# A change to a kernel

A Trainium2 kernel in raw Bass. Each change is traced through the code before it is run; then its result is given, and at the end why.

## The inputs

From the reference program:

~~~python
kernel_name = 'mk_prb_d1_jaxref_r8_a4b6ab'
~~~

The reference program's inputs, by name, type and shape:

~~~text
L0_attn_hidden_states: float32 [4, 256, 256]
L0_attn_w_qkv: float32 [256, 8192]
L0_attn_w_z: float32 [256, 4096]
L0_attn_w_b: float32 [256, 32]
L0_attn_w_a: float32 [256, 32]
L0_attn_w_out: float32 [4096, 256]
L0_attn_conv_w: float32 [8192, 4]
L0_attn_dt_bias: float32 [32]
L0_attn_A_log: float32 [32]
L0_attn_norm_weight: float32 [128]
L0_ffn_router_w: float32 [256, 8]
L0_ffn_w1: float32 [8, 256, 1024]
L0_ffn_w2: float32 [8, 512, 256]
L0_ffn_w_gate: float32 [256, 1024]
L0_ffn_w_up: float32 [256, 1024]
L0_ffn_w_down: float32 [1024, 256]
~~~

## The kernel

This version passes the check below. Parts that the changes do not touch are left out, as marked.

~~~python
from contextlib import ExitStack
import concourse.bass as bass
from concourse import mybir
F32 = mybir.dt.float32
F32R = mybir.dt.float32r
I32 = mybir.dt.int32
U32 = mybir.dt.uint32
ALU = mybir.AluOpType
ACT = mybir.ActivationFunctionType
P = 128
B, S, D = 4, 256, 256
T = B * S
NT = T // P
KD = D // P
HK, HV = 16, 32
REP = HV // HK
E, F = 8, 512
ES = 1024 // F
EA = E + ES
FJ = F // P
KS = 4
NBLK = 2 + 2 * REP
BH = B * REP
NM = BH * 2
C32, C64 = 32, 64
EC = 384
EPS_L2 = 1e-6
EPS_RMS = 1e-6
EPS_LN = 1e-5
LOG1P = 15
def at_least(eng, sem, per_group, group, count):
    value = group * per_group + count
    if isinstance(value, int) and value <= 0:
        return
    eng.wait_ge(sem, value)
def build(nc, x, w_heads, w_out, w_b, w_a, dt_bias, A_log, norm_w, router_w, w_up, w_down, out):
    n_dram = nc.dram_tensor("n_scratch", (4, REP * B * 3, C32, C32), F32).ap()
    r_dram = nc.dram_tensor("r_scratch", (4, 2 * REP * B, C32, C32), F32).ap()
    rt_dram = nc.dram_tensor("rt_scratch", (4, 2 * REP * B, C32, C32), F32).ap()
    eg_dram = nc.dram_tensor("eg_scratch", (HK, REP * B * EC), F32).ap()
    with ExitStack() as ctx:
        def sb(name, shape, dt=F32, where=ctx):
            return where.enter_context(nc.sbuf_tensor(name, shape, dt))
        def sem(name, where=ctx):
            return where.enter_context(nc.semaphore(name))
# ... lines 46 to 64 left out
        NB = 2 * T // P + E - 1
        xs_dram = nc.dram_tensor("xs_scratch", (NB * P, D), F32).ap()
        ys_dram = nc.dram_tensor("ys_scratch", (NB * P, D), F32).ap()
        with ExitStack() as c2:
# ... lines 69 to 116 left out
            pg = [c2.enter_context(nc.psum_tensor(f"pg{i}", [P, 512], F32)) for i in range(2)]
            pu = [c2.enter_context(nc.psum_tensor(f"pu{i}", [P, 512], F32)) for i in range(2)]
            pd = [c2.enter_context(nc.psum_tensor(f"pd{i}", [P, 512], F32)) for i in range(2)]
            px = [c2.enter_context(nc.psum_tensor(f"px{i}", [P, 512], F32)) for i in range(2)]
# ... lines 121 to 156 left out
            DVE_XN, ACT_STD = 2 * NT + 4, 1
            ACT_XT, ACT_XHI = ACT_STD + 4, ACT_STD + 8
            N_LO = DVE_XN + 4
            SHARED = [(s, j, half) for s in range(ES) for half in range(2) for j in range(FJ)]
            NS = len(SHARED)
            ROUTED = 16 + 2 * NT
            N_ABS, N_SP = 2, 17
            with nc.Block() as block:
# ... lines 165 to 234 left out
                    def split(s):
                        gp.wait_ge(w_hi, s + 1)
                        if s:
                            gp.wait_ge(u_full, s * NS // ES)
                        gp.tensor_tensor(w1lo[:], w1a[:, E - ES + s], w1hi[:].bitcast(F32), ALU.subtract).then_inc(w_lo, 1)
# ... lines 240 to 253 left out
                    def hi(s):
                        a.wait_ge(shared_in[s], 32)
                        if s:
                            a.wait_ge(u_full, s * NS // ES)
                        a.copy(w1hi[:], w1a[:, E - ES + s]).then_inc(w_hi, 1)
# ... lines 259 to 292 left out
                    def turned(j):
                        a.wait_ge(ht_full, j + 1)
                        if j > 1:
                            a.wait_ge(y_full, j - 1)
                        a.copy(hbT[j % 2], pd[j % 2][:]).then_inc(ht_made, 1)
# ... lines 298 to 307 left out
                    def step(ins):
                        count[0] += 1
                        ins.then_inc(route, 1)
                        v.wait_ge(route, count[0])
# ... lines 312 to 352 left out
                    def soften(ins):
                        done[0] += 1
                        ins.then_inc(decay, 1)
                        v.wait_ge(decay, done[0])
# ... lines 357 to 383 left out
                    def add(n):
                        v.wait_ge(d_full, n + 1)
                        if n == 0:
                            v.wait_ge(acc_in, 1)
                        if n >= NT // 2:
                            v.wait_ge(d_added, n - NT // 2 + 1)
                        t = 2 * n % NT
                        v.tensor_tensor(acc[:, t:t + 2, :].rearrange("p t d -> p (t d)"), pd[n % 2][:],
                                        acc[:, t:t + 2, :].rearrange("p t d -> p (t d)"), ALU.add).then_inc(d_added, 1)
# ... lines 393 to 437 left out
                    def turned(j):
                        v.wait_ge(xt_full, j + 1)
                        if j > 1:
                            v.wait_ge(u_full, NS + j - 1)
                        v.tensor_copy(xsT[j % 2][:], px[0][:, 0:D].rearrange("p (k t) -> p k t", k=KD)).then_inc(xt_made, 1)
                    def result(j):
                        v.wait_ge(y_full, j + 1)
                        if j > 1:
                            v.wait_ge(ys_out[j % 2], 16 * (j // 2))
                        v.tensor_copy(yb[j % 2], px[1][:, 0:D]).then_inc(y_made, 1)
# ... lines 448 to 465 left out
                def _(te):
# ... lines 467 to 516 left out
                    def turn_rows(j):
                        te.wait_ge(xs_in[j % NT], 16 * (j // NT + 1))
                        if j:
                            te.wait_ge(xt_made, j)
                        else:
                            te.wait_ge(decay, 1)
                        for k in range(KD):
                            ins = te.transpose(px[0][:, k * P:(k + 1) * P], xn[:, j % NT, k * P:(k + 1) * P], ident)
                        ins.then_inc(xt_full, 1)
                    def block_up(j, e):
                        te.wait_ge(xt_made, j + 1)
                        for bank, f0, made, released in ((pg, 0, g_full, silu_done), (pu, F, u_full, h_made)):
                            te.wait_ge(released, NS + j - 1)
                            for k in range(KD):
                                ins = te.matmul(bank[j % 2][:], xsT[j % 2][:, k, :],
                                                w1a[:, bass.ds(e, 1), k, f0:f0 + F].rearrange("p o f -> p (o f)"),
                                                start=(k == 0), stop=(k == KD - 1))
                            ins.then_inc(made, 1)
                    def turn_hidden(j):
                        te.wait_ge(h_made, NS + j + 1)
                        if j > 1:
                            te.wait_ge(ht_made, j - 1)
                        else:
                            te.wait_ge(d_added, NT)
                        for i in range(FJ):
                            ins = te.transpose(pd[j % 2][:, i * P:(i + 1) * P], hb[j % 2][:, i * P:(i + 1) * P], ident)
                        ins.then_inc(ht_full, 1)
                    def block_down(j, e):
                        te.wait_ge(ht_made, j + 1)
                        if j:
                            te.wait_ge(y_made, j)
                        else:
                            te.wait_ge(route, ROUTED)
                        for i in range(FJ):
                            ins = te.matmul(px[1][:, 0:D], hbT[j % 2][:, i * P:(i + 1) * P],
                                            w2a[:, bass.ds(e, 1), i, :].rearrange("p o d -> p (o d)"),
                                            start=(i == 0), stop=(i == FJ - 1))
                        ins.then_inc(y_full, 1)
# ... lines 555 to 557 left out
                    te.matmul(pR[:, 0:NT * E], earlier[:], either[:], start=True, stop=True)
                    te.matmul(pR[:, NT * E:2 * NT * E], every[:], either[:], start=True, stop=True).then_inc(counted, 1)
                    for n in range(2, 8):
                        up(n)
# ... lines 562 to 583 left out
        with ExitStack() as c3:
# ... lines 585 to 598 left out
            sqe = [sb(f"sqe{i}", [P, NT], F32, c3) for i in range(2)]
            rk2 = sb("rk2", [P, NT], F32, c3)
            wneg = sb("wneg", [P, NT, REP], F32, c3)
            ssk = sb("ssk", [P, NT], F32, c3)
            nm = [sb(f"nm{i}", [P, BH, 2, EC], F32, c3) for i in range(2)]
            halves = [sb(f"halves{i}", [P, NM * C64], F32, c3) for i in range(2)]
            rb = halves[0][C64:P].rearrange("p (i c) -> p i c", c=C32)
            prod = halves[1][C64:P, 0:256]
            rbt = halves[1][C64:P].rearrange("p (i c) -> p i c", c=C32)
            t64 = halves[1][0:C64].rearrange("p (m t) -> p m t", t=C64)
            rf = sb("rf", [P, NM, P], F32, c3)
            zz = sb("zz", [P, NM, P], F32, c3)
            p2 = zz[C64:P, :, 0:C64]
            p1 = sb("p1", [P, NM, C32], F32, c3)
            tc2 = p1
# ... lines 614 to 619 left out
            pj = [c3.enter_context(nc.psum_tensor(f"pj{i}", [P, 2, S], F32)) for i in range(2)]
            pk1 = c3.enter_context(nc.psum_tensor("pk1", [P, 2, S], F32))
            pk2 = c3.enter_context(nc.psum_tensor("pk2", [P, 2, P], F32))
            ra = [c3.enter_context(nc.psum_tensor(f"ra{i}", [P, 512], F32)) for i in range(2)]
            rv = [c3.enter_context(nc.psum_tensor(f"rv{i}", [P, 512], F32)) for i in range(2)]
# ... lines 625 to 641 left out
            r_out = sem("inverse_blocks_out", c3)
            rb_in = sem("blocks_in", c3)
            elim = sem("elimination_step", c3)
# ... lines 645 to 651 left out
            o_sq = sem("output_squared", c3)
            f_step = sem("norm_factor_step", c3)
            f_root = sem("norm_factor_root", c3)
            acc_step = sem("acc_first_head", c3)
            init = sem("heads_init", c3)
            out_sem = sem("out_written", c3)
            NELIM = 2 * (C32 - 2) + 2
            ORDER = ("Z0 SO Z1 SQ Z2 K0 Z3 K1 P4 OUT0 K2 P5 OUT1 P6 OUT2 P7 OUT3 K3 LA1 OUT4 LA2 P0 OUT5 P1 LB1_0 LB1_1 LB2_0 OUT6 "
                     "LB2_1 OUT7 P2 U1_0 U1_1 N21_0 N21_1 U2_0 U2_1 VT0 O0 P3 O1 VT1 O2 VT2 O3 VT3").split()
            ORDER_A = ("SQ Z0 Z1 E0 E1 SO Z2 Z3 P4 W P5 SK S4 E2 S5 P6 P7 E3 LA1 S6 LA2 P0 S7 LB1_0 LB1_1 LB2_0 P1 LB2_1 S0 U1_0 U1_1 "
                       "S1 U2_0 U2_1 P2 VT0 O0 P3 O1 S2 VT1 O2 VT2 O3 S3 VT3").split()
            ORDER_V = ("D0 SO D1 SQ K0 D2 K1 OUT0 P4 OUT1 D3 P5 K2 OUT2 P6 OUT3 P7 K3 OUT4 P0 OUT5 OUT6 OUT7 P1 N21_0 N21_1 P2 O0 O1 "
                       "P3 O2 O3").split()
            RING_A = {"LA1": 1, "LA2": 1, "LB1": 2, "LB2": 2, "U1": 2, "U2": 2, "VT": 4}
            RING_V = {"SQ": 1, "N21": 2, "O": 4, "SO": 1, "OUT": 8}
            def kind(item):
                return item.split("_")[0] if "_" in item else (item if item in ("LA1", "LA2", "SQ", "SK", "SO", "W") else item.rstrip("0123456789"))
            EARLY = {"W", "P0", "P1", "P2", "P3", "S0", "S1", "S2", "S3"}
            FRONT = {"P", "S", "SQ", "SK", "K", "D", "E", "VT"}
            TAIL = {"SO", "OUT"}
            VTAIL = RING_V["SO"] + RING_V["OUT"]
            AFIRST, VFIRST = RING_A["VT"], RING_V["SQ"]
            APER, VPER = sum(RING_A.values()), sum(RING_V.values())
            class Iteration:
                def __init__(self, b, odd, order, early=True, front=True, back=True, tail=True, behind=None):
                    def present(order):
                        return [i for i in order if (early if i in EARLY else front if kind(i) in FRONT else
                                                    tail if kind(i) in TAIL else back)]
# ... lines 680 to 688 left out
                    def before(i):
                        if i < 0:
                            return 0, 0
                        v = VFIRST + VPER * i - (VTAIL if i else 0) - (RING_V["SQ"] if i == NG else 0)
                        return AFIRST + APER * i, v
# ... lines 694 to 702 left out
                def p(self, item):
                    return self.pbase + self.ppos[item] + 1
                def a(self, item):
                    return self.abase + self.apos[item] + 1
                def v(self, item):
                    return self.vbase + self.vpos[item] + 1
                def a_before(self, item):
                    if isinstance(self.b, int) and self.b <= 0:
                        return AFIRST if self.b == 0 and kind(item) in FRONT else 0
                    return AFIRST + APER * (self.b - 1) + FULL_A[item] + 1
                def v_before(self, item):
                    if isinstance(self.b, int) and self.b <= 0:
                        return VFIRST if self.b == 0 and kind(item) in FRONT else 0
                    return VFIRST - VTAIL + VPER * (self.b - 1) + FULL_V[item] + 1
            FULL_A = {i: n for n, i in enumerate([i for i in ORDER if kind(i) in RING_A])}
            FULL_V = {i: n for n, i in enumerate([i for i in ORDER if kind(i) in RING_V])}
            NG = HK
            PER_PIECES = 12
# ... lines 721 to 737 left out
            def number(item):
                return int(item.split("_")[1]) if "_" in item else int(item[len(kind(item)):])
            def piece(j):
                return (j % 2, j // 2) if j < 4 else (j // 2, j % 2)
            def piece_of(it, item):
                if kind(item) == "Z":
                    return it.b, it.odd, 8 + number(item)
                j = number(item)
                return (it.b + 2, it.odd, j) if j < 4 else (it.b + 1, 1 - it.odd, j)
            def col(half_):
                return slice(half_ * 512, (half_ + 1) * 512)
            block = c3.enter_context(nc.Block())
            @block.sync
            def _(sp):
                def load_weights(n):
                    at_least(sp, head_w_hi, 1, n, 0)
                    at_least(sp, head_w_lo, 2, n, 0)
                    sp.dma_start(wraw[:], w_heads[bass.ds(n, 1)].rearrange("o p f -> p (o f)")).then_inc(head_w_in, 16)
                def load_decays(n):
                    at_least(sp, nm_made, 16, n, 0)
                    sp.dma_start(eg[:].rearrange("p r b s -> p (r b s)"),
                                 eg_dram[bass.ds(n, 1), :].rearrange("o n -> (o n)").partition_broadcast(P)).then_inc(eg_in, 16)
                def load_w_out(n, it):
                    sp.wait_ge(v_free, it.v("OUT7"))
                    sp.dma_start(wo[:], w_out[bass.ds(n, 1)].rearrange("o p r d -> p (o r) d")).then_inc(wo_in, 16)
                def blocks_out(n, par):
                    at_least(sp, nm_made, 16, n, 16)
                    for q in range(4):
                        first = C32 * q
                        cols = nm[par][first:first + C32].rearrange("p m w e -> p (m w e)").rearrange("p (k s) -> p k s", s=S)
                        sp.dma_start(n_dram[q].rearrange("k i x -> i k x"), cols[:, :, first:first + C32]
                                     ).then_inc(blocks_out_sem, 16)
                    at_least(sp, blocks_out_sem, 64, n, 64)
                    at_least(sp, r_out, 32, n, 0)
                    for c in range(2):
                        sp.dma_start(rb[2 * NM * c:2 * NM * (c + 1)],
                                     n_dram.rearrange("q (m k) i x -> k q m (i x)", k=3)[c]).then_inc(rb_in, 16)
                def blocks_back(n, it):
                    if isinstance(n, int) and n == 0:
                        sp.wait_ge(init, 3)
                    sp.wait_ge(elim, NELIM * n + NELIM - 1)
                    for c in range(2):
                        sp.dma_start(r_dram[:, c * BH:(c + 1) * BH].rearrange("q m i x -> q m (i x)"),
                                     rb[2 * NM * c:2 * NM * (c + 1)]).then_inc(r_out, 16)
                    sp.wait_ge(elim, NELIM * n + NELIM)
                    for c in range(2):
                        sp.dma_start(rt_dram[:, c * BH:(c + 1) * BH].rearrange("q m i x -> q m (i x)"),
                                     rbt[2 * NM * c:2 * NM * (c + 1)]).then_inc(rt_out, 16)
                    sp.wait_ge(r_out, 32 * n + 32)
                    at_least(sp, a_full, 1, it.a_before("U2_1"), 0)
                    for q in range(4):
                        rows = slice(C32 * q, C32 * (q + 1))
                        src = r_dram[q].rearrange("m i c -> i m c")
                        sp.dma_start(rf[rows, :, C32 * q:C32 * (q + 1)], src).then_inc(back_in, 16)
                    sp.wait_ge(rt_out, 32 * n + 32)
                    for q, tile in enumerate((t64[0:C32, :, 0:C32], t64[C32:C64, :, C32:C64], tc2[C64:C64 + C32])):
                        sp.dma_start(tile, rt_dram[q].rearrange("m i c -> i m c")).then_inc(turned_in, 16)
                load_decays(0)
                sp.dma_start(wo[:], w_out[0]).then_inc(wo_in, 16)
                def run(it):
                    b = it.b
                    if "W" in it.items:
                        load_weights(b + 2)
                    if "LA1" in it.items:
                        blocks_back(b, it)
                    if "K3" in it.items:
                        blocks_out(b + 1, 1 - it.odd)
                        if "W" in it.items:
                            load_decays(b + 2)
                    if "OUT7" in it.vpos and "O3" in it.vpos:
                        load_w_out(b, it)
                    if "OUT7" in it.vpos and "O3" not in it.vpos:
                        out_v = out.rearrange("b (h p) d -> p (b h) d", p=P)
                        for t in range(0, NT, 4):
                            sp.wait_ge(v_free, it.v(f"OUT{t + 3}"))
                            sp.dma_start(out_v[:, t:t + 4, :], acc[:, t:t + 4, :]).then_inc(out_sem, 16)
                        sp.wait_ge(out_sem, 32)
                iterations(sp, run, ORDER_A + ORDER_V)
            @block.gpsimd
            def _(gp):
                def split_lo(n, par, it):
                    gp.wait_ge(head_w_in, 16 * n + 16)
                    if "Z3" in it.ppos:
                        gp.wait_ge(pj_full, it.p("Z3"))
                    at_least(gp, conv_step, 24, n, -24)
                    at_least(gp, elim, NELIM, n, -NELIM)
                    gp.tensor_copy(taps[par][:], wraw[:, KD * NBLK * P:].rearrange("p (c k) -> p c k", k=KS)).then_inc(head_w_lo, 1)
                    gp.wait_ge(head_w_hi, n + 1)
                    gp.tensor_tensor(wlo[par][:], wraw[:, 0:KD * NBLK * P].rearrange("p (k f) -> p k f", k=KD),
                                     whi[par][:].bitcast(F32), ALU.subtract).then_inc(head_w_lo, 1)
                def eliminate(n, it):
                    gp.wait_ge(rb_in, 32 * n + 32)
                    if "W" in it.items:
                        gp.wait_ge(head_w_lo, 2 * n + 4)
                    at_least(gp, rt_out, 32, n, 0)
                    gp.memset(rb.rearrange("p i c -> p (i c)")[:, 0:C32 * C32:C32 + 1], 1.0).then_inc(elim, 1)
                    count = 1
                    for t in range(C32 - 2, 0, -1):
                        w = C32 - 1 - t
                        tmp = prod[:, 0:t * w].rearrange("p (i c) -> p i c", c=w)
                        gp.wait_ge(elim, n * NELIM + count)
                        gp.tensor_tensor(tmp, rb[:, 0:t, t:t + 1].to_broadcast([4 * NM, t, w]),
                                         rb[:, t:t + 1, t + 1:].to_broadcast([4 * NM, t, w]), ALU.mult).then_inc(elim, 1)
                        gp.wait_ge(elim, n * NELIM + count + 1)
                        gp.tensor_tensor(rb[:, 0:t, t + 1:], rb[:, 0:t, t + 1:], tmp, ALU.add).then_inc(elim, 1)
                        count += 2
                    gp.wait_ge(elim, n * NELIM + count)
                    gp.tensor_copy(rbt, rb.rearrange("p i c -> p c i")).then_inc(elim, 1)
                gp.memset(rf[:], 0.0).then_inc(init, 1)
                gp.memset(t64, 0.0).then_inc(init, 1)
                gp.wait_ge(init, 2)
                gp.memset(prod, 0.0).then_inc(init, 1)
                gp.wait_ge(init, 3)
                for i in range(2 * NT):
                    gp.indirect_dma_start(out=yg[i], out_offset=None, in_=ys_dram,
                                          in_offset=bass.IndirectOffsetOnAxis(ap=posi[:, i:i + 1], axis=0)).then_inc(gathered, 16)
                gp.wait_ge(gathered, 2 * NT * 16)
                def run(it):
                    if "W" in it.items:
                        split_lo(it.b + 2, it.odd, it)
                    if "K3" in it.items:
                        eliminate(it.b + 1, it)
                iterations(gp, run, ["W", "K3"])
            @block.scalar
            def _(a):
                def split_hi(n, par, it):
                    a.wait_ge(head_w_in, 16 * n + 16)
                    if "Z3" in it.ppos:
                        a.wait_ge(pj_full, it.p("Z3"))
                    a.copy(whi[par][:], wraw[:, 0:KD * NBLK * P].rearrange("p (k f) -> p k f", k=KD)).then_inc(head_w_hi, 1)
                def tap(it, item):
                    n, par, j = piece_of(it, item)
                    a.wait_ge(pj_full, it.p(item))
                    if j == 0:
                        a.wait_ge(head_w_lo, 2 * n + 1)
                    at_least(a, silu_made, 8, n, j - 1)
                    a.activation(conv[j % 2][:], it.pbank[item][:], ACT.Copy,
                                 scale=taps[par][:, piece(j)[0], KS - 1:KS]).then_inc(tap_made, 1)
                def silu(n, it, q):
                    a.wait_ge(conv_step, 24 * n + 3 * (q + 1))
                    if q < 4:
                        blk, half = piece(q)
                        at_least(a, kk_full, B, n, 0)
                        a.activation(kq[:, 2 * half:2 * half + 2, blk, :], conv[q % 2][:], ACT.Silu).then_inc(silu_made, 1)
                    else:
                        at_least(a, a_full, 1, it.a_before("VT3"), 0)
                        a.activation(vT[:, q // 2 - 2, col(q % 2)], conv[q % 2][:].rearrange("p b s -> p (b s)"),
                                     ACT.Silu).then_inc(silu_made, 1)
                def gate(it, item):
                    j = number(item)
                    at_least(a, v_free, 1, it.v_before("O3"), 0)
                    a.wait_ge(pj_full, it.p(item))
                    a.activation(zs[:, j // 2, col(j % 2)], it.pbank[item][:].rearrange("p b s -> p (b s)"),
                                 ACT.Silu).then_inc(z_made, 1)
                def run(it):
                    b, odd, items = it.b, it.odd, it.items
                    n, par = b + 1, 1 - odd
                    for item in items:
# ... lines 896 to 916 left out
                            a.wait_ge(small, 3 * n + 1)
                            at_least(a, a_free, 1, it.a_before("VT3"), 0)
                            a.activation(ssk[:], sk[:], ACT.Sqrt).then_inc(sk_made, 1)
                        elif item == "LA1":
                            a.wait_ge(a_full, it.a(item))
                            bank = it.abank[item]
                            a.copy(p1[C32:C64].rearrange("p m t -> p (m t)"), bank[C32:C64, :])
                            a.copy(p1[C64 + C32:P].rearrange("p m t -> p (m t)"), bank[C64 + C32:P, :]).then_inc(a_free, 1)
                        elif item == "LA2":
                            a.wait_ge(a_full, it.a(item))
                            bank = it.abank[item][:].rearrange("p (m t) -> p m t", t=C32)
                            a.copy(rf[0:C32, :, C32:C64], bank[0:C32])
                            a.copy(t64[C32:C64, :, 0:C32], bank[C32:C64])
                            a.copy(rf[C64:C64 + C32, :, C64 + C32:P], bank[C64:C64 + C32]).then_inc(a_free, 1)
                        elif k == "LB2":
                            i = number(item)
                            a.wait_ge(a_full, it.a(item))
                            a.copy(rf[0:C64, 8 * i:8 * i + 8, C64:P],
                                   it.abank[item][0:C64].rearrange("p (m t) -> p m t", t=C64)).then_inc(a_free, 1)
                        elif k == "LB1":
                            i = number(item)
                            if isinstance(b, int) and b == 0 and i == 0:
                                a.wait_ge(mixed, 2 * NT)
                            a.wait_ge(a_full, it.a(item))
                            a.copy(p2[:, 8 * i:8 * i + 8, :], it.abank[item][C64:P].rearrange("p (m t) -> p m t", t=C64)).then_inc(a_free, 1)
                        elif k in ("U1", "U2"):
                            i, c = number(item), int(k == "U2")
                            a.wait_ge(a_full, it.a(item))
                            a.copy(zz[:, c * BH + 4 * i:c * BH + 4 * i + 4, :], it.abank[item][:].rearrange("p (m t) -> p m t", t=P)).then_inc(a_free, 1)
                        elif k == "VT":
                            i = number(item)
# ... lines 948 to 950 left out
                            for r in range(REP):
                                for c in range(2):
                                    ins = a.activation(vn[:, c * BH + 2 * i + r, :], it.abank[item][:, (2 * r + c) * P:(2 * r + c + 1) * P],
                                                       ACT.Copy, scale=ssk[:, 2 * i + c:2 * i + c + 1])
                            ins.then_inc(a_free, 1)
                        elif k == "O":
                            i = number(item)
# ... lines 958 to 967 left out
            def _(v):
                def convolve(it, item):
                    n, par, j = piece_of(it, item)
                    v.wait_ge(tap_made, 8 * n + j + 1)
                    for s in range(1, KS):
                        if s > 1:
                            v.wait_ge(conv_step, 24 * n + 3 * j + s - 1)
                        y = conv[j % 2][:, :, s:S]
                        v.scalar_tensor_tensor(out=y, in0=it.pbank[item][:, :, 0:S - s],
                                               scalar=taps[par][:, piece(j)[0], KS - 1 - s:KS - s], in1=y,
                                               op0=ALU.mult, op1=ALU.add).then_inc(conv_step, 1)
                def decays(n, b_):
                    if b_ == 0:
                        v.wait_ge(eg_in, 16 * n + 16)
                    for r in range(REP):
                        decay = eg[:, r, b_, 0:S]
                        v.tensor_tensor_scan(decay, decay, start[:, 0:S], 0.0, ALU.mult, ALU.add).then_inc(decay_made, 1)
                def key_scales(n, it, par):
                    bank = it.vbank["SQ"]
                    v.wait_ge(v_full, it.v("SQ"))
# ... lines 988 to 991 left out
                    v.tensor_scalar(sqe[par][:].rearrange("p (b c) -> p b c", c=2), sums[:, :, 1, :], EPS_L2, EPS_RMS * P,
                                    ALU.add, ALU.mult).then_inc(v_free, 1)
                    v.wait_ge(small, 3 * n + 1)
                    v.reciprocal(rk2[:], sk[:]).then_inc(small, 1)
                    v.wait_ge(small, 3 * n + 2)
                    v.scalar_tensor_tensor(out=wneg[:], in0=beta[:, bass.ds(n, 1), :, :].rearrange("p o t r -> p (o t) r"),
                                           scalar=-1.0, in1=rk2[:].unsqueeze(2).to_broadcast([P, NT, REP]),
                                           op0=ALU.mult, op1=ALU.mult).then_inc(small, 1)
                def decayed(n, par, b_):
                    if b_ == 0:
                        v.wait_ge(small, 3 * n + 3)
                    v.wait_ge(kk_full, B * n + b_ + 1)
                    v.wait_ge(cross_made, 2 * B * n + 2 * b_ + 2)
                    for c, bank, lo, hi, at in ((0, pk1, 0, S, P), (1, pk2, S, EC, 0)):
                        w = hi - lo
                        for r in range(REP):
                            bh = b_ * REP + r
                            v.scalar_tensor_tensor(out=nm[par][:, bh, :, lo:hi], in0=bank[:], scalar=wneg[:, 2 * b_ + c, r:r + 1],
                                                   in1=eg[:, r, b_, at:at + w].unsqueeze(1).to_broadcast([P, 2, w]),
                                                   op0=ALU.mult, op1=ALU.mult).then_inc(nm_made, 1)
                def combine():
                    v.wait_ge(gathered, 2 * NT * 16)
                    for i in range(2 * NT):
                        t = i % NT
                        if i >= NT:
                            v.wait_ge(mixed, i - NT + 1)
                        v.scalar_tensor_tensor(out=acc[:, t, :], in0=yg[i], scalar=s12[:, i // NT, t:t + 1],
                                               in1=acc[:, t, :], op0=ALU.mult, op1=ALU.add).then_inc(mixed, 1)
                    v.wait_ge(mixed, 2 * NT)
                def run(it):
                    b, odd, items = it.b, it.odd, it.items
                    n, par = b + 1, 1 - odd
                    if not isinstance(b, int) or b >= 0:
                        v.wait_ge(v_free, it.vbase)
                    for item in items:
                        k = kind(item)
                        if item == "P0" and isinstance(b, int) and b == -1:
                            combine()
                        if k == "P":
                            convolve(it, item)
                        elif item == "SQ":
                            key_scales(n, it, par)
                        elif k == "D":
                            decays(n, number(item))
                        elif k == "K":
                            decayed(n, par, number(item))
                        elif k == "N21":
                            i = number(item)
                            v.wait_ge(v_full, it.v(item))
                            part = vn[:, BH + 4 * i:BH + 4 * i + 4, :]
                            v.tensor_tensor(part, it.vbank[item][:].rearrange("p (m t) -> p m t", t=P), part, ALU.add).then_inc(v_free, 1)
                        elif k == "O":
                            i = number(item)
                            if i == 0:
                                v.wait_ge(z_made, 4 * b + 4)
                                if "OUT7" in it.vpos:
                                    v.wait_ge(v_full, it.v("OUT7"))
                            v.wait_ge(o_sq, 4 * b + i + 1)
                            v.scalar_tensor_tensor(out=gated[:, :, i * S:(i + 1) * S],
                                                   in0=it.vbank[item][:].rearrange("p (r s) -> p r s", r=2),
                                                   scalar=nwneg[:, 0:1], in1=zs[:, :, i * S:(i + 1) * S],
                                                   op0=ALU.mult, op1=ALU.mult).then_inc(v_free, 1)
                        elif item == "SO":
                            v.wait_ge(v_full, it.v(item))
                            v.transpose(osum, it.vbank[item][:].rearrange("p (t x) -> p t x", x=C32)).then_inc(o_turned, 1)
                            v.wait_ge(o_turned, b)
                            for r in range(REP):
                                ins = v.scalar_tensor_tensor(out=f2[:, :, r].rearrange("p (i c) -> p i c", c=2),
                                                             in0=osum[:, :, 0].rearrange("p (i r c) -> p i r c", r=REP, c=2)[:, :, r, :],
                                                             scalar=1.0 / P, in1=sqe[par][:].rearrange("p (i c) -> p i c", c=2),
                                                             op0=ALU.mult, op1=ALU.add)
                            ins.then_inc(v_free, 1)
                        elif k == "OUT":
                            t = number(item)
                            if t == 0:
                                v.wait_ge(f_root, b)
                                v.reciprocal(fr[:], fr[:]).then_inc(f_step, 1)
                                v.wait_ge(f_step, b)
                            v.wait_ge(v_full, it.v(item))
                            bank = it.vbank[item]
                            v.scalar_tensor_tensor(out=acc[:, t, :], in0=bank[:, 0:D], scalar=fr[:, t, 0:1], in1=acc[:, t, :],
                                                   op0=ALU.mult, op1=ALU.add).then_inc(acc_step, 1)
                            v.wait_ge(acc_step, NT * (b - 1) + t + 1)
                            v.scalar_tensor_tensor(out=acc[:, t, :], in0=bank[:, D:2 * D], scalar=fr[:, t, 1:2], in1=acc[:, t, :],
                                                   op0=ALU.mult, op1=ALU.add).then_inc(v_free, 1)
                iterations(v, run, ORDER_V)
            @block.tensor
            def _(te):
                def emptied(it, item):
                    n, par, j = piece_of(it, item)
                    if j >= 8:
                        te.wait_ge(z_made, 4 * n + j - 7)
                    else:
                        te.wait_ge(conv_step, 24 * n + 3 * (j + 1))
# ... lines 1086 to 1100 left out
                def fill_a(it, item, after=None):
                    place = it.apos[item] - 1 if after is None else max(it.apos[item] - 1, it.apos[after] + 1)
                    at_least(te, a_free, 1, it.abase, place)
                    return it.abank[item]
                def fill_v(it, item, after=None):
                    place = it.vpos[item] - 1 if after is None else max(it.vpos[item] - 1, it.vpos[after] + 1)
                    at_least(te, v_free, 1, it.vbase, place)
                    return it.vbank[item]
                def across(par, m, first, size):
                    at = S * (m // BH) + first + size
                    return nm[par][first:first + size, m % BH, 0, at:at + size]
                def run(it):
# ... lines 1113 to 1115 left out
                    for item in items:
# ... lines 1117 to 1127 left out
                        elif k == "K":
# ... lines 1129 to 1133 left out
                            at_least(te, nm_made, 16, n, 4 * i)
                            te.matmul(pk2[:], kq[:, i, 0, P:S], kq[:, i, :, P:S], start=True, stop=True).then_inc(kk_full, 1)
                        elif k == "VT":
                            i = number(item)
# ... lines 1138 to 1142 left out
                                                       vT[:, r, (2 * i + c) * P:(2 * i + c + 1) * P], ident)
                            ins.then_inc(a_full, 1)
                        elif item == "LA1":
                            if isinstance(b, int) and b == 0:
                                te.wait_ge(init, 3)
                            te.wait_ge(nm_made, 16 * b + 16)
                            te.wait_ge(turned_in, 48 * b + 48)
                            bank = fill_a(it, item)
                            for m in range(NM):
                                c = slice(m * C32, (m + 1) * C32)
                                te.matmul(bank[C32:C64, c], across(odd, m, 0, C32), t64[0:C32, m, 0:C32], start=True, stop=True,
                                          tile_position=(0, C32))
                                ins = te.matmul(bank[C64 + C32:P, c], across(odd, m, C64, C32), tc2[C64:C64 + C32, m, :],
                                                start=True, stop=True, tile_position=(C64, C64 + C32))
                            ins.then_inc(a_full, 1)
                        elif item == "LA2":
                            te.wait_ge(back_in, 64 * b + 64)
                            bank = fill_a(it, item, "LA1")
                            for m in range(NM):
                                c = slice(m * C32, (m + 1) * C32)
                                te.matmul(bank[0:C32, c], p1[C32:C64, m, :], rf[C32:C64, m, C32:C64], start=True, stop=True,
                                          tile_position=(C32, 0))
                                te.matmul(bank[C32:C64, c], rf[C32:C64, m, C32:C64], p1[C32:C64, m, :], start=True, stop=True,
# ... lines 1166 to 1192 left out
                        elif k == "N21":
                            i = number(item)
                            te.wait_ge(a_free, it.a(f"U1_{i}"))
                            bank = fill_v(it, item)
                            for q in range(4):
# ... lines 1198 to 1200 left out
                        elif k == "O":
                            i = number(item)
                            te.wait_ge(a_free, it.a("U2_1"))
                            bank = fill_v(it, item)
                            for r in range(REP):
# ... lines 1206 to 1227 left out
def kernel(L0_attn_hidden_states, L0_attn_w_qkv, L0_attn_w_z, L0_attn_w_b, L0_attn_w_a, L0_attn_w_out, L0_attn_conv_w,
# ... lines 1229 to 1232 left out
    from concourse.bass_utils import run_bass_kernel_spmd
    def blocks(w, first, count):
        w = np.asarray(w)[:, first * P:(first + HK * count) * P]
        return w.reshape(KD, P, HK, count, P).transpose(2, 1, 0, 3, 4)
    def conv_blocks(w, first, count):
        return np.asarray(w)[first * P:(first + HK * count) * P].reshape(HK, count, P, KS).transpose(0, 2, 1, 3)
    wqkv, cw = L0_attn_w_qkv, L0_attn_conv_w
# ... lines 1240 to 1256 left out
    args = {name: nc.dram_tensor(name, a.shape, mybir.dt.from_np(a.dtype), kind="ExternalInput").ap()
            for name, a in arrays.items()}
    out = nc.dram_tensor("out", (B, S, D), F32, kind="ExternalOutput").ap()
# ... lines 1260 to 1263 left out
~~~

## The check

Each version is built for the chip and then run in the instruction-level simulator with its race detector on. The run must end, and the outputs must be finite and agree with the reference within bounds. A version can fail by a data race, a semaphore race, a deadlock, NaN or inf, wrong values, a read of memory that it has not written, or a refusal by the build. The simulator fills memory that was never written with NaN and refuses most reads of bytes that still belong to an earlier tile. The race detector takes semaphore waits and drains, with what follows from them, as order. Queue order serves between TensorE's matmuls and transposes, except in the row-tile case below; on another engine it does not order a compute instruction's write after an earlier compute instruction's read, whatever the distance. It also counts as data races, when nothing orders them, two engines on one PSUM bank and 32-partition quadrant, reads included; two matmuls from different row tiles of one tiling mode into one bank and quadrant; and two Pool instructions in which different Q7 cores both read or both write the same 16 partitions, the cores being counted from each operand's start partition. A wait on an engine's compute instruction covers its earlier compute instructions. Most reads of SBUF or PSUM bytes last written under another tensor's name are refused, padding included.

## Change 1, to the kernel above

~~~diff
--- before.py
+++ after.py
@@ -34,9 +34,9 @@
         return
     eng.wait_ge(sem, value)
 def build(nc, x, w_heads, w_out, w_b, w_a, dt_bias, A_log, norm_w, router_w, w_up, w_down, out):
-    n_dram = nc.dram_tensor("n_scratch", (4, REP * B * 3, C32, C32), F32).ap()
-    r_dram = nc.dram_tensor("r_scratch", (4, 2 * REP * B, C32, C32), F32).ap()
-    rt_dram = nc.dram_tensor("rt_scratch", (4, 2 * REP * B, C32, C32), F32).ap()
+    n_dram = nc.dram_tensor("n_scratch", (4, 2, REP * B, C32, C32), F32).ap()
+    r_dram = nc.dram_tensor("r_scratch", (2, 4, 2 * REP * B, C32 // 2, C32), F32).ap()
+    rt_dram = nc.dram_tensor("rt_scratch", (2, 4, 2 * REP * B, C32, C32 // 2), F32).ap()
     eg_dram = nc.dram_tensor("eg_scratch", (HK, REP * B * EC), F32).ap()
     with ExitStack() as ctx:
         def sb(name, shape, dt=F32, where=ctx):
@@ -602,9 +602,12 @@
             ssk = sb("ssk", [P, NT], F32, c3)
             nm = [sb(f"nm{i}", [P, BH, 2, EC], F32, c3) for i in range(2)]
             halves = [sb(f"halves{i}", [P, NM * C64], F32, c3) for i in range(2)]
-            rb = halves[0][C64:P].rearrange("p (i c) -> p i c", c=C32)
-            prod = halves[1][C64:P, 0:256]
-            rbt = halves[1][C64:P].rearrange("p (i c) -> p i c", c=C32)
+            HR = C32 // 2
+            rows = sb("rows", [P, HR * C32 + 136], F32, c3)
+            nb = halves[0][:].rearrange("p (i c) -> p i c", c=C32)
+            rbt = halves[0][:, 0:C32 * HR].rearrange("p (c i) -> p c i", i=HR)
+            rb = rows[:, 0:HR * C32].rearrange("p (i c) -> p i c", c=C32)
+            prod = rows[:, HR * C32:]
             t64 = halves[1][0:C64].rearrange("p (m t) -> p m t", t=C64)
             rf = sb("rf", [P, NM, P], F32, c3)
             zz = sb("zz", [P, NM, P], F32, c3)
@@ -655,7 +658,7 @@
             acc_step = sem("acc_first_head", c3)
             init = sem("heads_init", c3)
             out_sem = sem("out_written", c3)
-            NELIM = 2 * (C32 - 2) + 2
+            NELIM = 2 * (C32 - 1) + 4
             ORDER = ("Z0 SO Z1 SQ Z2 K0 Z3 K1 P4 OUT0 K2 P5 OUT1 P6 OUT2 P7 OUT3 K3 LA1 OUT4 LA2 P0 OUT5 P1 LB1_0 LB1_1 LB2_0 OUT6 "
                      "LB2_1 OUT7 P2 U1_0 U1_1 N21_0 N21_1 U2_0 U2_1 VT0 O0 P3 O1 VT1 O2 VT2 O3 VT3").split()
             ORDER_A = ("SQ Z0 Z1 E0 E1 SO Z2 Z3 P4 W P5 SK S4 E2 S5 P6 P7 E3 LA1 S6 LA2 P0 S7 LB1_0 LB1_1 LB2_0 P1 LB2_1 S0 U1_0 U1_1 "
@@ -764,34 +767,33 @@
                     at_least(sp, nm_made, 16, n, 16)
                     for q in range(4):
                         first = C32 * q
-                        cols = nm[par][first:first + C32].rearrange("p m w e -> p (m w e)").rearrange("p (k s) -> p k s", s=S)
-                        sp.dma_start(n_dram[q].rearrange("k i x -> i k x"), cols[:, :, first:first + C32]
-                                     ).then_inc(blocks_out_sem, 16)
-                    at_least(sp, blocks_out_sem, 64, n, 64)
-                    at_least(sp, r_out, 32, n, 0)
-                    for c in range(2):
-                        sp.dma_start(rb[2 * NM * c:2 * NM * (c + 1)],
-                                     n_dram.rearrange("q (m k) i x -> k q m (i x)", k=3)[c]).then_inc(rb_in, 16)
+                        cols = nm[par][first:first + C32].rearrange("p m w e -> p (m w e)").rearrange("p (m k s) -> p k m s", k=3, s=S)
+                        for k in range(2):
+                            sp.dma_start(n_dram[q, k].rearrange("m i x -> i m x"), cols[:, k, :, first:first + C32]
+                                         ).then_inc(blocks_out_sem, 16)
+                    at_least(sp, blocks_out_sem, 128, n, 128)
+                    at_least(sp, rt_out, 16, n, 0)
+                    for h in range(2):
+                        sp.dma_start(halves[0][C64 * h:C64 * (h + 1)],
+                                     n_dram.rearrange("q k m i x -> (q k m) (i x)")).then_inc(rb_in, 16)
                 def blocks_back(n, it):
                     if isinstance(n, int) and n == 0:
                         sp.wait_ge(init, 3)
                     sp.wait_ge(elim, NELIM * n + NELIM - 1)
-                    for c in range(2):
-                        sp.dma_start(r_dram[:, c * BH:(c + 1) * BH].rearrange("q m i x -> q m (i x)"),
-                                     rb[2 * NM * c:2 * NM * (c + 1)]).then_inc(r_out, 16)
+                    sp.dma_start(r_dram.rearrange("h q m i x -> (h q m) (i x)"), rows[:, 0:HR * C32]).then_inc(r_out, 16)
                     sp.wait_ge(elim, NELIM * n + NELIM)
-                    for c in range(2):
-                        sp.dma_start(rt_dram[:, c * BH:(c + 1) * BH].rearrange("q m i x -> q m (i x)"),
-                                     rbt[2 * NM * c:2 * NM * (c + 1)]).then_inc(rt_out, 16)
-                    sp.wait_ge(r_out, 32 * n + 32)
+                    sp.dma_start(rt_dram.rearrange("h q m c i -> (h q m) (c i)"), halves[0][:, 0:C32 * HR]).then_inc(rt_out, 16)
+                    sp.wait_ge(rt_out, 16 * n + 16)
                     at_least(sp, a_full, 1, it.a_before("U2_1"), 0)
+                    for q, tile, step in ((0, t64[0:C32], C32), (1, t64[C32:C64, :, HR:], C32), (2, tc2[C64:C64 + C32], HR)):
+                        for h in range(2):
+                            sp.dma_start(tile[:, :, h * step:h * step + HR], rt_dram[h, q].rearrange("m c i -> c m i")
+                                         ).then_inc(turned_in, 16)
+                    sp.wait_ge(r_out, 16 * n + 16)
                     for q in range(4):
-                        rows = slice(C32 * q, C32 * (q + 1))
-                        src = r_dram[q].rearrange("m i c -> i m c")
-                        sp.dma_start(rf[rows, :, C32 * q:C32 * (q + 1)], src).then_inc(back_in, 16)
-                    sp.wait_ge(rt_out, 32 * n + 32)
-                    for q, tile in enumerate((t64[0:C32, :, 0:C32], t64[C32:C64, :, C32:C64], tc2[C64:C64 + C32])):
-                        sp.dma_start(tile, rt_dram[q].rearrange("m i c -> i m c")).then_inc(turned_in, 16)
+                        for h in range(2):
+                            sp.dma_start(rf[C32 * q + h:C32 * (q + 1):2, :, C32 * q:C32 * (q + 1)],
+                                         r_dram[h, q].rearrange("m i x -> i m x")).then_inc(back_in, 16)
                 load_decays(0)
                 sp.dma_start(wo[:], w_out[0]).then_inc(wo_in, 16)
                 def run(it):
@@ -826,22 +828,27 @@
                     gp.tensor_tensor(wlo[par][:], wraw[:, 0:KD * NBLK * P].rearrange("p (k f) -> p k f", k=KD),
                                      whi[par][:].bitcast(F32), ALU.subtract).then_inc(head_w_lo, 1)
                 def eliminate(n, it):
-                    gp.wait_ge(rb_in, 32 * n + 32)
                     if "W" in it.items:
                         gp.wait_ge(head_w_lo, 2 * n + 4)
-                    at_least(gp, rt_out, 32, n, 0)
-                    gp.memset(rb.rearrange("p i c -> p (i c)")[:, 0:C32 * C32:C32 + 1], 1.0).then_inc(elim, 1)
-                    count = 1
-                    for t in range(C32 - 2, 0, -1):
-                        w = C32 - 1 - t
-                        tmp = prod[:, 0:t * w].rearrange("p (i c) -> p i c", c=w)
-                        gp.wait_ge(elim, n * NELIM + count)
-                        gp.tensor_tensor(tmp, rb[:, 0:t, t:t + 1].to_broadcast([4 * NM, t, w]),
-                                         rb[:, t:t + 1, t + 1:].to_broadcast([4 * NM, t, w]), ALU.mult).then_inc(elim, 1)
-                        gp.wait_ge(elim, n * NELIM + count + 1)
-                        gp.tensor_tensor(rb[:, 0:t, t + 1:], rb[:, 0:t, t + 1:], tmp, ALU.add).then_inc(elim, 1)
+                    at_least(gp, elim, NELIM, n, 0)
+                    at_least(gp, r_out, 16, n, 0)
+                    first = n * NELIM
+                    gp.memset(rows[:, 0:HR * C32], 0.0).then_inc(elim, 1)
+                    gp.wait_ge(elim, first + 1)
+                    for h in range(2):
+                        gp.memset(rows[C64 * h:C64 * (h + 1), h:HR * C32:C32 + 2], 1.0).then_inc(elim, 1)
+                    count = 3
+                    gp.wait_ge(rb_in, 32 * n + 32)
+                    for t in range(C32 - 1):
+                        w, r = C32 - 1 - t, t // 2 + 1
+                        tmp = prod[:, 0:r * w].rearrange("p (i c) -> p i c", c=w)
+                        gp.wait_ge(elim, first + count)
+                        gp.tensor_tensor(tmp, rb[:, 0:r, t:t + 1].to_broadcast([P, r, w]),
+                                         nb[:, t:t + 1, t + 1:].to_broadcast([P, r, w]), ALU.mult).then_inc(elim, 1)
+                        gp.wait_ge(elim, first + count + 1)
+                        gp.tensor_tensor(rb[:, 0:r, t + 1:], rb[:, 0:r, t + 1:], tmp, ALU.add).then_inc(elim, 1)
                         count += 2
-                    gp.wait_ge(elim, n * NELIM + count)
+                    gp.wait_ge(elim, first + count)
                     gp.tensor_copy(rbt, rb.rearrange("p i c -> p c i")).then_inc(elim, 1)
                 gp.memset(rf[:], 0.0).then_inc(init, 1)
                 gp.memset(t64, 0.0).then_inc(init, 1)
@@ -920,13 +927,16 @@
                         elif item == "LA1":
                             a.wait_ge(a_full, it.a(item))
                             bank = it.abank[item]
-                            a.copy(p1[C32:C64].rearrange("p m t -> p (m t)"), bank[C32:C64, :])
-                            a.copy(p1[C64 + C32:P].rearrange("p m t -> p (m t)"), bank[C64 + C32:P, :]).then_inc(a_free, 1)
+                            for end in (C64, P):
+                                ins = a.copy(p1[end - C32:end].rearrange("p m (i h) -> p m h i", h=2),
+                                             bank[end - C32:end].rearrange("p (m h i) -> p m h i", h=2, i=HR))
+                            ins.then_inc(a_free, 1)
                         elif item == "LA2":
                             a.wait_ge(a_full, it.a(item))
                             bank = it.abank[item][:].rearrange("p (m t) -> p m t", t=C32)
                             a.copy(rf[0:C32, :, C32:C64], bank[0:C32])
-                            a.copy(t64[C32:C64, :, 0:C32], bank[C32:C64])
+                            a.copy(t64[C32:C64].rearrange("p m (h j) -> p m h j", h=2)[:, :, :, 0:HR],
+                                   bank[C32:C64].rearrange("p m (i h) -> p m h i", h=2))
                             a.copy(rf[C64:C64 + C32, :, C64 + C32:P], bank[C64:C64 + C32]).then_inc(a_free, 1)
                         elif k == "LB2":
                             i = number(item)
@@ -938,7 +948,8 @@
                             if isinstance(b, int) and b == 0 and i == 0:
                                 a.wait_ge(mixed, 2 * NT)
                             a.wait_ge(a_full, it.a(item))
-                            a.copy(p2[:, 8 * i:8 * i + 8, :], it.abank[item][C64:P].rearrange("p (m t) -> p m t", t=C64)).then_inc(a_free, 1)
+                            a.copy(p2[:, 8 * i:8 * i + 8, :].rearrange("p m (j h) -> p m h j", h=2),
+                                   it.abank[item][C64:P].rearrange("p (m h j) -> p m h j", h=2, j=C32)).then_inc(a_free, 1)
                         elif k in ("U1", "U2"):
                             i, c = number(item), int(k == "U2")
                             a.wait_ge(a_full, it.a(item))
@@ -1146,17 +1157,18 @@
                             if isinstance(b, int) and b == 0:
                                 te.wait_ge(init, 3)
                             te.wait_ge(nm_made, 16 * b + 16)
-                            te.wait_ge(turned_in, 48 * b + 48)
+                            te.wait_ge(turned_in, 96 * b + 96)
                             bank = fill_a(it, item)
+                            first_t = t64[0:C32].rearrange("p m (h j) -> p m h j", h=2)[:, :, :, 0:HR]
                             for m in range(NM):
                                 c = slice(m * C32, (m + 1) * C32)
-                                te.matmul(bank[C32:C64, c], across(odd, m, 0, C32), t64[0:C32, m, 0:C32], start=True, stop=True,
+                                te.matmul(bank[C32:C64, c], across(odd, m, 0, C32), first_t[:, m], start=True, stop=True,
                                           tile_position=(0, C32))
                                 ins = te.matmul(bank[C64 + C32:P, c], across(odd, m, C64, C32), tc2[C64:C64 + C32, m, :],
                                                 start=True, stop=True, tile_position=(C64, C64 + C32))
                             ins.then_inc(a_full, 1)
                         elif item == "LA2":
-                            te.wait_ge(back_in, 64 * b + 64)
+                            te.wait_ge(back_in, 128 * b + 128)
                             bank = fill_a(it, item, "LA1")
                             for m in range(NM):
                                 c = slice(m * C32, (m + 1) * C32)
~~~

### Trace

1. Hunks in order.
 - DRAM: `n_dram` becomes (4,2,8,32,32) and drops block k=2. `r_dram` becomes (2,4,16,16,32) and `rt_dram` (2,4,16,32,16).
 - SBUF: new `rows` [128, 512+136]. `nb` and `rbt` are views of `halves[0]`; `rb` and `prod` are views of `rows`.
 - `NELIM` goes from 62 to 66.
 - sync: `blocks_out` issues 8 stores and 2 loads; `blocks_back` issues one store each to `r_dram` and `rt_dram`, then 6 `turned_in` and 8 `back_in` DMAs.
 - gpsimd: `eliminate` is rewritten for forward rows split by parity over 128 partitions.
 - scalar: the LA1, LA2 and LB1 copies gain permuting views.
 - tensor: thresholds become 96 and 128; LA1 reads `first_t`.

2. Sizes. B=4, REP=2, BH=8, NM=16, S=256, EC=384. `halves` is [128,1024], so `nb` is p × 32 × 32, exactly 1024. `rbt` takes columns 0:512 and `rb` takes 512. In `prod`, r·w with r=t//2+1 and w=31-t gives: t=14, 8·17=136; t=15, 8·16=128; t=16, 9·15=135; t=13, 7·18=126; t=18, 10·13=130. The maximum is 136, which fits. `rows` adds 2592 bytes per partition; the total cannot be formed from the printed lines.

3. Name clash. `rows` was a local slice in the old `blocks_back`; the new body no longer assigns it, so the closure reaches the tile. Whether a left-out line binds `rows` elsewhere is not shown. `first` in `eliminate` and `blocks_out` is local.

4. Store indices. `nm[par][first:first+32]` is flattened to 8·2·384=6144, which is 24 blocks of 256, seen as m=8, k=3. Old k=0 and k=1 were the blocks used with `n_dram...[c]` for c=0,1. Block k=0 covers w=0, e 0..255. Block k=1 covers w=0 e 256..383 and then w=1 e 0..127. `across` reads `at = S*(m//BH)+first+size` from w=0, the same base of 256 per half. The diagonal for k=1 lies at 256+first, up to 256+96+32=384, inside w=0. Block k=2 lies in w=1 and is never read, so dropping it loses nothing. Order (q k m) gives partition q·16+k·8+m, i.e. q·16+M with M=c·8+m. This agrees with `r_dram`'s q, m=16.

5. Store waits. 8·16=128 per head, and `at_least(sp, blocks_out_sem, 128, n, 128)` waits for all of it. Overwriting `n_dram` on the next head must follow the loads of it: the same queue's `blocks_back(n)` waits on `elim`, which Pool increments after `rb_in` 32n+32. That covers the DRAM reads.

6. Loading `halves[0]` while `rbt` is being read: `at_least(sp, rt_out, 16, n, 0)` waits for n earlier stores of `halves[0][:,0:512]`. Pool's earlier reads of `nb` end before its final `elim`, which sync awaited before issuing the `rt_out` store. For n=0, does any other code use `halves[0]`? The old code used only [64:128] of it through `rb`; the left-out lines give no other reader. The old load to `halves[0]` also had no init wait at n=0, so that gate is not newly missing.

7. Partitions 0:64 of `halves[0]`. Names are first written by the loads: C64·1024 elements for each h, both halves in full. All of `nb` is then defined. The source `(q k m) (i x)` merges contiguously: 64 rows of 1024. Legal and matching.

8. Pool elimination arithmetic. `rb` row i in half h is full row 2i+h (the memset strides h, h+34, ...: element i·34+h, that is row i, column 2i+h; for h=1, 1:512:34 runs to 15·34+1=511). Step t: for local rows 0..t//2, columns t+1.. gain R[:,t]·N[t,t+1:]. Is this X = X·N + I, with N strictly upper? For R=(I-N)^-1, R[i,j]=δ+Σ_{t<j}R[i,t]N[t,j]. At step t, column t is final. Rows with 2i+h>t have R[i,t]=0, and including one such row is harmless (at t even, h=1, row t//2 is row t+1, zero in column t). Range r=t//2+1 covers all rows up to t. Does the old version compute the same? It took t descending, with `rb[0:t,t]` times row t. Elimination with t from 30 down adds N[i,t]·R[t,:]. The same inverse follows, with upper entries only.

9. Is the lower part of N a concern? Old `rb` held the loaded block in place, lower triangle included, and went out to `r_dram` with it. So the block's lower part must already be zero (the mask lies in the left-out lines), or else unused. New `rows` has zeros below. New reads use only `nb[t,t+1:]`, the strict upper part. Fine in both cases.

10. Elim counts. First memset 1, two unit memsets →3, then 31 pairs → 3+62=65, then the copy 66 = 2·31+4. The loop begins waiting first+3, next first+4, and so on; the final wait is first+65. `blocks_back` waits NELIM-1=65 before storing `rows`, and 66 before `rbt`. Matching. `split_lo`'s `at_least(gp, elim, NELIM, n, -NELIM)` still means NELIM·(n-1), scaling by itself; split_lo(b+2) precedes eliminate(b+1), so elim reaches at most NELIM·(b+1), which equals NELIM·(n-1). Satisfied.

11. Do the two unit memsets race with each other? h=0 covers partitions 0:64, h=1 covers 64:128; different cores and partitions. Counting is by start partition: with cores taken from each operand's start, both memsets use cores 0..3, each writing different partitions; no partition is written by two cores. Previously Pool operands sat on partitions 64:128 (cores 0–3 counted from 64), now on 0:128 (cores 0–7). The unit memset h=1 writes partitions 64..127 on cores 0..3, while the [128] operations there use cores 4..7. That is a crossing of cores: full memset (waited by first+1) closes before; unit memsets before the first multiply: wait first+3 closes after. The first tmp multiply writes `prod`, which prior operations wrote through waited semaphores. Between heads: `at_least(gp, elim, NELIM, n, 0)` orders the rows memset after the earlier copy, and `r_out` 16n after the store's read. Each closes.

12. Final copy: `rbt` overlaps `nb` in `halves[0]`, and its write must follow reads of `nb`; the wait first+65 covers the last add and the earlier multiplies. `rbt` as (c i) written: rbt[p,c,i] = element c·16+i. The `tensor_copy` out `p c i`, in `rb` "p c i": shapes 32×16 agree. The source is `rows`, so no self-overlap.

13. `init` and `prod`. `gp.memset(prod, 0.0)` after init 2 still reaches 3, now on `rows[:,512:648]`. Every `tmp` is written before it is read anyway. The old memset of `prod` wrote `halves[1][64:128]`; is `halves[1]` upper half read elsewhere now? Old users were `prod` and `rbt` only, both moved. `t64` is partitions 0:64, memset in full. At the `indirect_dma_start` stage nothing touches these. Is eliminate(0)'s first memset ordered against the `prod` memset? Different columns.

14. `r_dram` write: rows' partition h·64+q·16+m against `(h q m) (i x)`, 512 elements. Good. `rt_dram` likewise with (c i). Overwriting `r_dram` next head needs the `back_in` loads done: LA2 waits `back_in` 128b+128 and its later results feed `a_full`; sync's next `blocks_back` waits `elim` of head n+1. Is that after back_in loads of head n? Pool does eliminate(n+1) after `rb_in`, gated by sync `nm_made` 16(n+1)+16. Vector must have passed the iteration that includes N21, gated by `v.wait_ge(v_free, it.vbase)` and per-item waits. Within iteration b, K3 for b+1 precedes N21 in ORDER_V, so `nm_made` for b+1 alone does not wait for LA2 of b. Sync order: in iteration b, `blocks_back(b)`, then `blocks_out(b+1)`; in iteration b+1, `blocks_back(b+1)` stores to `r_dram` after `elim` 66(b+2)-1. Does anything before it imply `back_in` of b done? `load_w_out(b, it)` waits `v_free` for OUT7 of iteration b, whose head is b-1. OUT7 follows OUT6, and tensor ORDER places LA2, LB1 and LB2_0 before OUT6 on TensorE, so OUT7's result follows LA2's matmul, whose wait `back_in` 128b+128 came first. The vector waits `v_full` for OUT7. That closes for b≥1. For b=0 the first iteration may lack OUT: the `tail` value it is given is in the left-out `iterations`. There, sync's `load_weights(b+2)` in iteration 1 waits `head_w_hi` 3, which is split_hi(2) in scalar iteration 0, before LA1 — not enough alone. `load_decays(2)` in iteration 0 waits `nm_made` 32.

15. Following b=0 further: `rb_in` of head 1 and `elim` of head 1 do not imply LA2(0). Sync's `nm_made` 32 comes from K3 of iteration 0, which on vector waits `kk_full` B·1+4: TensorE's K3 in ORDER precedes LA1. So iteration 1's store to `r_dram` could lack order with iteration 0's loads, unless another wait intervenes. In iteration 1, `load_weights(3)` waits `head_w_lo` 2·3=6; the Pool's split_lo(2) waits `pj_full` Z3. Still before LA2. But `blocks_out(2)` comes after `blocks_back(1)`. The old version had the same shape: stores after `elim`, loads counted by `back_in`. In it `rb_in` waited `r_out` 32n and the sequence of waits was identical in kind; if order was found there it came from `head_w_hi`, `elim`, or from eliminate(2)... The new waits `at_least(gp, elim, NELIM, n, 0)` drop nothing from that set: removed Pool `rt_out` 32n and sync `r_out` 32n are replaced by `r_out` 16n and `rt_out` 16n, all counts of stores. None of these is the `back_in` order.

16. One further wait: eliminate(1) waits `head_w_lo` 2·0+4=4, split_lo(1), early. Thus for the DRAM reuse at b=0→1 the order has not been found in the waits followed so far. With `tail` by default True, OUT in iteration 0 exists unless the left-out line says otherwise; `SO` in `before(i)` shows `(VTAIL if i else 0)` subtracted, so iteration 0 lacks the tail. A possible race then sits in `r_dram`/`rt_dram` in both versions.

17. Correction to 15: `elim` of head 1 is raised by Pool alone, in order, behind its `r_out` and `rb_in` waits. But sync itself, in iteration 1, `load_weights`' `at_least(sp, head_w_hi, 1, n, 0)`, n=3: three splits, heads 0,1,2. Scalar's split(2) in iteration 0 is W, before LA1 in ORDER_A. So no. The store to `rt_dram` likewise precedes the `a_full` wait. The loads and stores share the sync queue, which the Trainium skill says does not order DMAs. Before, `r_dram` stores had predecessors of the same kind. The check's detector accepted that relation, so an order not found above is implied.

18. `turned_in` DMAs moved ahead of the `r_out` wait, still after `a_before("U2_1")`. The targets: `t64[0:32,:,h·32:h·32+16]`, `t64[32:64,:,32:][..., h·... ]`: with `t64[C32:C64, :, HR:]` and step 32, columns 16+32h to 32+32h; `tc2[..., h·16]`. `t64` rows now are permuted: column h·32+j, j<16 for block 0, local row 2j+h; j≥16 for block 1. `tc2` is `p1` at 64:96, contiguous h·16+i. Are `t64` lower readers done? U2_1 of the earlier iteration is the same wait as before. The zero regions: rows 0:32 at columns 16:32 and 48:64 must be LA2's or zero. Old: `t64[0:32,:,32:64]` stayed zero, and [32:64,:,0:32] came from LA2. New: rows 0:32, j≥16 stay zero; rows 32:64 j<16 come from LA2's copy. Consistent.

19. LA1 matmul: lhsT `across`, rhs `first_t[:,m]`, [32,2,16], 32 columns in (h,i) order. Output bank columns are (h i). Scalar copy reads bank `(m h i)` as `p m h i`, writes `p1` viewed `(i h)` as `p m h i`; this restores natural order. `tc2` columns are likewise (h i). Both un-permuted. LA2: stationary `p1`, moving `rf` natural; second output, lhsT `rf[32:64]`, rhs `p1`, natural columns (i h) copied to h, j<16: element 2i+h to column h·32+i. Consistent. `rf` loads: rows 32q+h step 2 get 16 rows, source i=16; natural rows. The destination partition step of 2 is in dim 0; whether the DMA builder takes a stride of 2 rows is plausible, since a DMA addresses partitions through dim 0.

20. LB1: the bank columns are (m h j), j=32, over `t64` (64 columns), copied to `p2` viewed `(j h)`: column 2j+h. For block 0, h·32+j, j<16 → 2j+h <32; for block 1, j=16+i → 32+2i+h. Natural order. Scalar copies with 4-D patterns [64,8,2,32] fit. The LA2 copy is [32,16,2,16], also four dims. The matmul's moving [32,2,16] is fine. `t64` also used elsewhere in lines 1166–1192 as LB1's moving operand and possibly in LB2 or U1; if U reads `t64` as the top-left transposed block, e.g. as stationary, its columns would be permuted. Those lines are left out; the natural use of a lhsT `t64` for LB2 would yield row-permuted output in `rf[0:64,:,64:128]`.

21. LB2's question: output is R11·N12·R22 in `rf[0:64,...,64:128]`, by analogy with LA2, whose natural output used `p1` as lhsT and `rf` as rhs. LB1 = N12ᵀ·R11ᵀ from `across` and `t64`; then LB2 uses `p2` and `rf`. `p2` in natural order is sufficient, so LB2 need not read `t64`.

22. Weighing. Counts, permutations and waits agree. The riskiest new access is the `nb` load over `rbt`, closed by `at_least(sp, rt_out, 16, n, 0)`; next the memset of `rows` while its store reads, closed by `at_least(gp, r_out, 16, n, 0)`. Residual risk: the unseen SBUF total and the DRAM reuse. A pass is expected.

Verdict before the run: it passes the check (chance of passing: 73 in 100).

### Result

The version passed the check. It also gave the right result on a Trainium2 chip.

## Why change 1 passed

A near version failed with a data race:

~~~text
RaceCondition: Single-core race (core 0)
WRITE(rows) without proper synchronization with prior op READ(rows) which is Pool instruction #1075, but this WRITE is only synchronized with Pool instructions through #1074.
Prior Instruction I-5969 :  PL TensorCopy wait:S[elimination_step]>=989 out=[dt.float32@halves0_set:[[1024, 128], [1, 512]]] in=[dt.float32@rows_set:[[648, 128], [1, 32], [32, 16]]]  update:S[elimination_step]++1
Current Instruction I-5971 :  PL Memset wait:S[inverse_blocks_out]>=240 out=[dt.float32@rows_set:[[648, 128], [1, 512]]] mode=Const constant=0  update:S[elimination_step]++1
~~~

From that version to this one:

~~~diff
--- before.py
+++ after.py
@@ -831,4 +831,5 @@
                     if "W" in it.items:
                         gp.wait_ge(head_w_lo, 2 * n + 4)
+                    at_least(gp, elim, NELIM, n, 0)
                     at_least(gp, r_out, 16, n, 0)
                     first = n * NELIM
~~~

The easiest place to break is the start of `eliminate`. `gp.memset(rows[:, 0:HR * C32], 0.0)` clears `rows`, which two readers may still hold: the sync store to `r_dram`, and Pool's own `gp.tensor_copy(rbt, ...)` of the previous head.

`at_least(gp, r_out, 16, n, 0)` covers only the store. That store starts at `NELIM * n + NELIM - 1`, before the copy's own increment.

The message shows this. The copy waits for 989 = 66·14 + 65, so it belongs to head 14. The memset waits for `inverse_blocks_out` 240 = 16·15, so it belongs to head 15, and is ordered only through #1074, one instruction short of the copy.

The added `at_least(gp, elim, NELIM, n, 0)` waits for 66·15 = 990, the copy's completion. The deciding rule is the check's: outside TensorE, queue order does not order a compute instruction's write after an earlier compute instruction's read.

On heads with "W", `split_lo(b + 2)` already waits for `NELIM` times b+1, the same value. Head 15 would need a split of head 16, while `HK` is 16. The missing "W" is therefore the likely reason the race appears there; `iterations` is left out.

The trace in hindsight. The forecast was right. Step 11 decided it: the new `elim` wait "orders the rows memset after the earlier copy". Step 22 names the memset only against the store's read, and no step noticed that the line matters only where "W" is absent.

One false step is in 16: "eliminate(1) waits `head_w_lo` 2·0+4=4, split_lo(1)". With n=1 the value is 2·1+4 = 6, the split of head 2. Step 11 also slips when it first gives the two unit memsets "different cores and partitions": counted from each operand's start both use cores 0 to 3, as its next sentence says, and only the partitions differ.

The doubt in steps 14 to 17 about reusing `r_dram` and `rt_dram` stayed open. The run reports no race there, but the review did not find what orders it. Steps 20 and 21 guessed at left-out matmuls; the correct values bear the column order out. The stride-2 partition DMA of step 19 and the space sum of step 2 were accepted.

To carry over. When a buffer gets a second reader on the engine that later overwrites it, check that a wait covers that reader's completion too, not just the DMA store's. Check it on the last iterations, where conditional work and its waits drop out.
